# A change to a kernel

A Trainium2 kernel in raw Bass. Each change is traced through the code before it is run; then its result is given, and at the end why.

## The inputs

From the reference program:

~~~python
kernel_name = 'mk_decoder_preln_d2_seqx_r4_e7abf7'
~~~

The reference program's inputs, by name, type and shape:

~~~text
x: float32 [4, 512, 512]
ctx_1024: float32 [4, 512, 256]
L0_attn_in_proj_w: float32 [2048, 512]
L0_attn_conv_w: float32 [1024, 4]
L0_attn_conv_b: float32 [1024]
L0_attn_x_proj_w: float32 [160, 1024]
L0_attn_dt_ln_w: float32 [128]
L0_attn_B_ln_w: float32 [16]
L0_attn_C_ln_w: float32 [16]
L0_attn_dt_proj_w: float32 [1024, 128]
L0_attn_dt_bias: float32 [1024]
L0_attn_A_log: float32 [1024, 16]
L0_attn_D_skip: float32 [1024]
L0_attn_out_proj_w: float32 [512, 1024]
L0_xattn_Wq: float32 [512, 2048]
L0_xattn_Wk: float32 [256, 2048]
L0_xattn_Wv: float32 [256, 2048]
L0_xattn_Wo: float32 [2048, 512]
L0_xattn_gq: float32 [128]
L0_xattn_gk: float32 [128]
L0_ffn_gate_w: float32 [8, 512]
L0_ffn_W: float32 [512, 512]
L0_ffn_atoms: float32 [64, 4096]
L0_ffn_expert_atom_weights: float32 [8, 64]
L0_ffn_importance: float32 [8, 4096]
L0_ffn_mask_idx: int32 [4096]
L1_attn_Wq: float32 [512, 512]
L1_attn_Wk: float32 [512, 512]
L1_attn_Wv: float32 [512, 512]
L1_attn_Wo: float32 [512, 512]
L1_xattn_Wq: float32 [512, 512]
L1_xattn_bq: float32 [512]
L1_xattn_Wk: float32 [256, 512]
L1_xattn_bk: float32 [512]
L1_xattn_Wv: float32 [256, 512]
L1_xattn_bv: float32 [512]
L1_xattn_Wkv_dca: float32 [256, 1024]
L1_xattn_bkv_dca: float32 [1024]
L1_xattn_qn_w: float32 [32]
L1_xattn_qn_b: float32 [32]
L1_xattn_kn_w: float32 [32]
L1_xattn_kn_b: float32 [32]
L1_xattn_kn_dca_w: float32 [32]
L1_xattn_kn_dca_b: float32 [32]
L1_xattn_Wo: float32 [512, 512]
L1_xattn_bo: float32 [512]
L1_ffn_gate_w: float32 [12, 512]
L1_ffn_w1: float32 [12, 64, 512]
L1_ffn_w2: float32 [12, 512, 64]
L1_ffn_w3: float32 [12, 64, 512]
~~~

## The kernel

This version passes the check below. Parts that the changes do not touch are left out, as marked.

~~~python
import math
from contextlib import ExitStack, contextmanager
import numpy as np
import concourse.bass as bass
from concourse import mybir
F32 = mybir.dt.float32
BF16 = mybir.dt.bfloat16
I32 = mybir.dt.int32
U32 = mybir.dt.uint32
ALU = mybir.AluOpType
ACT = mybir.ActivationFunctionType
AX_X = mybir.AxisListType.X
ABSMAX = bass.bass_isa.ReduceOp.absmax
ds = bass.ds
P = 128
NB = 4
S = 512
H = 512
T = NB * S
TT = S // P
HC = H // P
FIRST_SEM = 200
MAGIC = 12582912.0
@contextmanager
def section(nc, *names):
    with ExitStack() as ctx:
        sems = [ctx.enter_context(nc.semaphore(n, num=FIRST_SEM + k)) for k, n in enumerate(names)]
        with nc.Block() as block:
            yield (block, *sems)
        nc.all_engine_barrier(sems_to_clear=range(FIRST_SEM, FIRST_SEM + len(names)))
class Order:
    def __init__(self, eng, sem):
        self.eng, self.sem, self.n = eng, sem, 0
    def after(self, ins):
        ins.then_inc(self.sem, 1)
        self.n += 1
        self.eng.wait_ge(self.sem, self.n)
def flat(ap):
    return ap.rearrange("p a n -> p (a n)")
def spread(ap, n):
    return ap.unsqueeze(1).broadcast_to([ap.shape[0], n, ap.shape[1]])
def along(ap, n):
    return ap.unsqueeze(2).broadcast_to([ap.shape[0], ap.shape[1], n])
def rsqrt(dve, own, r, v, t):
    own.after(dve.tensor_scalar(t.bitcast(I32), v.bitcast(I32), 1, None, ALU.logical_shift_right))
    own.after(dve.tensor_scalar(r.bitcast(I32), t.bitcast(I32), -1.0, float(0x5F3759DF), ALU.mult, ALU.add))
    for _ in range(4):
        own.after(dve.tensor_tensor(t, r, r, ALU.mult))
        own.after(dve.scalar_tensor_tensor(out=t, in0=t, scalar=-0.5, in1=v, op0=ALU.mult, op1=ALU.mult))
        own.after(dve.scalar_tensor_tensor(out=r, in0=t, scalar=1.5, in1=r, op0=ALU.add, op1=ALU.mult))
def constants(nc, ident, identb):
    with section(nc, "const_pool", "const_dve") as (block, s_pool, s_dve):
        @block.gpsimd
        def _(pool):
            pool.memset(ident[:], 0.0).then_inc(s_pool, 1)
            pool.wait_ge(s_pool, 1)
            pool.affine_select(out=ident[:], in_=ident[:], compare_op=ALU.not_equal, fill=1.0, base=0,
                               pattern=[[-1, P]], channel_multiplier=1).then_inc(s_pool, 1)
        @block.vector
# ... lines 60 to 82 stand in the diff
                return xT[:, :, t * P:(t + 1) * P], ps[:, t % R, :].rearrange("p (c t) -> p c t", c=HC)
            @block.vector
            def _(dve):
# ... lines 86 to 92 stand in the diff
                    lo, hi = g * NT // GR, (g + 1) * NT // GR
                    for t in range(lo, hi):
                        ins = dve.bn_stats(st[:, t, :], xa[:, t, :])
                    own.after(ins)
                    for t in range(lo, hi):
                        ins = dve.bn_aggr(mv[:, t, :], st[:, t, :])
                    own.after(ins)
                    own.after(dve.tensor_scalar(rs[:, 0, lo:hi], mv[:, lo:hi, 1], 1e-5, None, ALU.add))
                    rsqrt(dve, own, rs[:, 2, lo:hi], rs[:, 0, lo:hi], rs[:, 1, lo:hi])
                    if quant is not None:
                        own.after(dve.tensor_scalar(rs[:, 2, :], rs[:, 2, :], 1.0 / quant, None, ALU.mult))
                    dve.scalar_tensor_tensor(out=rs[:, 0, lo:hi], in0=mv[:, lo:hi, 0], scalar=-1.0, in1=rs[:, 2, lo:hi],
                                             op0=ALU.mult, op1=ALU.mult).then_inc(s_rs, 1)
                for t in range(NT + 2):
                    if t < NT and quant is not None:
                        rounded(t)
                    if t >= 2 and t - 2 not in by_act:
                        dve.wait_ge(s_tr, t - 1)
                        dve.tensor_copy(*out(t - 2)).then_inc(s_ed, 1)
            @block.scalar
            def _(act):
# ... lines 114 to 138 stand in the diff
S_IN, S_Z, S_U, S_DTLN, S_B, S_C, S_DT, S_Y = 0.05, 0.02, 0.01, 0.02, 0.02, 0.02, 0.01, 0.01
QCH = 2048
PAD = 4
W_IN, W_CONV, W_X, W_DT, W_OUT = range(5)
NG = 2
NCH = NS // NG
TPT = CT
def mamba(nc, A, x_dram, xa, u, gate, owq, dtq, zero, rmw, ident, identb):
    with ExitStack() as ctx:
        def sb(name, shape, dt, c=ctx):
            return c.enter_context(nc.sbuf_tensor(name, shape, dt))
# ... lines 150 to 155 left out
        mx = sb("mx", [P, 8], F32)
# ... lines 157 to 161 left out
        bct = sb("bct", [2 * NS, T], BF16)
        with ExitStack() as c2:
            xwq = sb("xwq", [P, CT, XP], BF16, c2)
            lnw = sb("lnw", [P, XP], F32, c2)
            wq = sb("wq", [P, HC, 2 * DIN], BF16, c2)
            mamba_weights(nc, A, u, gate, dtq, wq, owq, dwq, xwq, cw, cb, dtb, dsk, a_neg, lnw, mx, mxa, winv, wsc, kk, sel)
            hs = sb("hs", [P, CT, NB, PAD + S], BF16, c2)
            with ExitStack() as c3:
                xq = sb("xq", [P, HC, T], BF16, c3)
                table = rmw[0]
                rows = CELLS // 4
# ... lines 173 to 180 left out
def mamba_weights(nc, A, u, gate, dtq, wq, owq, dwq, xwq, cw, cb, dtb, dsk, a_neg, lnw, mx, mxa, winv, wsc, kk, sel):
    raw_in, raw_x, raw_dt, raw_out = raw_weights(u, gate, owq, dtq)
    near = gate[:].rearrange("p c t -> p (c t)").bitcast(F32)[:, 2 * QCH:4 * QCH].rearrange("p (k n) -> p k n", k=2)
    with ExitStack() as ctx:
# ... lines 185 to 188 left out
        with section(nc, "w_ld", "w_ln", "w_mx", "w_mxa", "w_exp", "w_own", "w_pool", "w_inv", "w_near", "w_int",
# ... lines 190 to 192 left out
            def _(sp):
                sp.dma_start(cw[:], A["conv_w"]).then_inc(s_ld, 16)
                sp.dma_start(cb[:], A["conv_b"]).then_inc(s_ld, 16)
                sp.dma_start(dtb[:], A["dt_bias"]).then_inc(s_ld, 16)
                sp.dma_start(dsk[:], A["D_skip"]).then_inc(s_ld, 16)
                sp.dma_start(alog[:], A["A_log"]).then_inc(s_ld, 16)
                sp.wait_ge(s_ld, 80)
            @block.scalar
            def _(act):
                act.dma_start(lnw[:], A["ln_ws"].partition_broadcast(P)).then_inc(s_ln, 16)
                act.wait_ge(s_ln, 16)
                act.wait_ge(s_ld, 80)
                act.activation(a_neg[:], alog[:], ACT.Exp).then_inc(s_exp, 1)
                act.wait_ge(s_inv, 1)
                for i, (w, lo, hi) in enumerate(chunks):
# ... lines 208 to 210 left out
                    act.activation(n, raws[w][:, lo:hi], ACT.Copy, scale=winv[:, w:w + 1], bias=MAGIC).then_inc(s_near, 1)
                    act.wait_ge(s_near, i + 1)
                    act.activation(n, n, ACT.Copy, bias=-MAGIC).then_inc(s_int, 1)
            @block.gpsimd
            def _(pool):
                pool.memset(sel[:], 0.0).then_inc(s_pool, 1)
                pool.wait_ge(s_pool, 1)
                pool.affine_select(out=sel[:], in_=sel[:], compare_op=ALU.not_equal, fill=1.0, base=0,
                                   pattern=[[-1, 2 * NS], [0, P]], channel_multiplier=1)
                pool.wait_ge(s_mx, 1)
                pool.partition_all_reduce(mxa[:], mx[:], P, ABSMAX).then_inc(s_mxa, 1)
            @block.vector
            def _(dve):
                own = Order(dve, s_own)
                own.after(dve.memset(mx[:], 1.0))
                for w in (W_IN, W_X, W_DT, W_OUT, W_CONV):
                    if w == W_CONV:
                        dve.wait_ge(s_ld, 80)
# ... lines 229 to 232 left out
                dve.reciprocal(winv[:], wsc[:]).then_inc(s_inv, 1)
# ... lines 234 to 244 left out
                for i, (w, lo, hi) in enumerate(chunks):
# ... lines 246 to 252 left out
                    dve.tensor_scalar(outs[w][:, lo:hi], n, MAGIC, MAGIC, ALU.add, ALU.subtract).then_inc(s_done, 1)
                dve.wait_ge(s_done, len(chunks))
                dve.tensor_scalar(dsk[:], dsk[:], S_U, None, ALU.mult)
                dve.wait_ge(s_exp, 1)
# ... lines 257 to 263 left out
CPT = 4
def in_proj_conv(nc, xa, xq, wq, hs, u, gate, cw, cb, kk, identb):
# ... lines 266 to 269 left out
    with ExitStack() as ctx:
        ps = ctx.enter_context(nc.psum_tensor("ip_ps", [P, 2, NB * S], F32))
# ... lines 272 to 275 left out
            def _(pool):
                pool.memset(hs[:, :, :, 0:PAD], 0.0)
        with nc.Fori(0, CT // CPT) as turn:
            with section(nc, "ip_mm", "ip_round", "ip_done", "cv_diag_s", "ip_own") as (
# ... lines 280 to 301 left out
                def _(act):
                    for k, (what, i) in enumerate(steps):
# ... lines 304 to 306 left out
                        if what == "conv":
                            ins = act.activation(t[:, k % 2, :], ps[:, k % 2, :], ACT.Silu,
                                                 scale=kk[:, W_CONV:W_CONV + 1], bias=cb[:, ds(turn * CPT + i, 1)])
                        else:
                            ins = act.activation(t[:, k % 2, :], ps[:, k % 2, :], ACT.Copy, scale=kk[:, W_IN:W_IN + 1],
                                                 bias=MAGIC)
# ... lines 313 to 335 left out
def x_proj(nc, u, xwq, bct, dtq, lnw, kk, identb):
    with ExitStack() as ctx:
        def sb(name, shape, dt):
            return ctx.enter_context(nc.sbuf_tensor(name, shape, dt))
        ps = ctx.enter_context(nc.psum_tensor("xp_ps", [P, TT, 512], F32))
# ... lines 341 to 419 left out
def scan(nc, xa, rmw, u, gate, bct, dtq, dwq, dtb, dsk, a_neg, sel, kk, ident):
    with ExitStack() as ctx:
        def sb(name, shape, dt):
            return ctx.enter_context(nc.sbuf_tensor(name, shape, dt))
# ... lines 424 to 434 left out
            def _(dve):
                dve.memset(lift[:, 0:1], 128.0 - MAGIC)
                dve.memset(lift[:, 1:2], 255.0)
                dve.tensor_scalar(dsk[:], dsk[:], 1.0 / (S_U * S_B * S_C), None, ALU.mult)
# ... lines 439 to 447 left out
def scan_prologue(nc, b, ctx, u, gate, bct, dtq, dwq, dtb, sel, kk, bc, v, e, dt, w):
    bp = ctx.enter_context(nc.psum_tensor("bc_ps", [P, 4, S], F32))
    dps = ctx.enter_context(nc.psum_tensor("dt_ps", [P, 4, S], F32))
    with section(nc, "bc_mm", "bc_cp", "dt_mm", "dt_rnd", "dt_t", "dt_v", "dt_av", "dt_e", "dt_ln", "dt_l", "dt_lp",
# ... lines 452 to 454 left out
        def _(pe):
            for j in range(CT):
                if j >= 4:
                    pe.wait_ge(s_rnd, j - 3)
                pe.matmul(dps[:, j % 4, :], dwq[:, j * P:(j + 1) * P], dtq[:, ds(b * S, S)], start=True,
                          stop=True).then_inc(s_dmm, 1)
            for m in range(2 * NS):
                if m >= 4:
                    pe.wait_ge(s_cp, m - 3)
                pe.matmul(bp[:, m % 4, :], sel[:, m, :], bct[:, ds(b * S, S)], start=True, stop=True).then_inc(s_mm, 1)
        @block.scalar
        def _(act):
            for j in range(CT):
                act.wait_ge(s_dmm, j + 1)
                act.activation(v[:, j, :], dps[:, j % 4, :], ACT.Copy, scale=kk[:, W_DT:W_DT + 1],
                               bias=MAGIC).then_inc(s_rnd, 1)
# ... lines 471 to 487 left out
        def _(pool):
            for j in range(CT):
                pool.wait_ge(s_l, j + 1)
                pool.wait_ge(s_ln, j + 1)
                pool.tensor_tensor(dt[:, j, :], dt[:, j, :], w[:, j % 2, :], ALU.add).then_inc(s_lp, 1)
# ... lines 493 to 521 left out
    step = (b * (CT // TPT) + jj) * TPT
# ... lines 523 to 529 left out
        def _(sp):
            for k in range(TPT):
                sp.wait_ge(s_scatter, (step + k + 1) * 16)
                sp.sem_inc(s_go, 1)
# ... lines 534 to 652 left out
        ps = ctx.enter_context(nc.psum_tensor("op_ps", [P, 8, H], F32))
        with section(nc, "op_mm", "op_out", *(f"op_x{b}" for b in range(NB))) as (block, s_mm, s_out, *s_x):
            @block.sync
            def _(sp):
                for b in range(NB):
                    sp.dma_start(xa[:, b * TT:(b + 1) * TT, :], x_dram[:, b * TT:(b + 1) * TT, :]).then_inc(s_x[b], 16)
                for b in range(NB):
                    sp.wait_ge(s_x[b], 16)
            @block.tensor
            def _(pe):
                for t in range(NB * TT):
                    if t >= 8:
                        pe.wait_ge(s_out, t - 7)
                    for c in range(CT):
                        ins = pe.matmul(ps[:, t % 8, :], yq[:, c, t * P:(t + 1) * P], owq[:, c, :],
                                        start=(c == 0), stop=(c == CT - 1))
                    ins.then_inc(s_mm, 1)
            @block.vector
            def _(dve):
                for t in range(NB * TT):
                    if t % TT == 0:
                        dve.wait_ge(s_x[t // TT], 16)
                    dve.wait_ge(s_mm, t + 1)
                    dve.scalar_tensor_tensor(out=xa[:, t, :], in0=ps[:, t % 8, :], scalar=kk[:, W_OUT:W_OUT + 1],
                                             in1=xa[:, t, :], op0=ALU.mult, op1=ALU.add).then_inc(s_out, 1)
# ... lines 678 to 681 left out
def cross0(nc, A, xa, ident):
    with ExitStack() as ctx:
        def sb(name, shape, dt=F32):
            return ctx.enter_context(nc.sbuf_tensor(name, shape, dt))
        xT = sb("c0_xT", [P, HC, T])
        cT = sb("c0_cT", [P, KC, T])
        wq = sb("c0_wq", [P, 2, HC, XD])
        wkv = sb("c0_wkv", [P, 2, KC, 2 * XD])
        wo = sb("c0_wo", [P, 2, H])
# ... lines 691 to 699 left out
        pr = sb("c0_p", [P, TT, S])
        pT = sb("c0_pT", [P, TT, S])
        oT = sb("c0_oT", [P, S])
        sm = sb("c0_sm", [P, 12, TT])
        rk, rqr, ssk, rq, mx, bias, l, rl = (sm[:, i, :] for i in (4, 5, 6, 7, 8, 9, 10, 11))
# ... lines 705 to 708 left out
        ps = ctx.enter_context(nc.psum_tensor("c0_ps", [P, 8, S], F32))
# ... lines 710 to 712 left out
            def _(dve):
                dve.memset(ones[:], 1.0)
                dve.tensor_tensor(gqk[:], g2[:, 0:1], g2[:, 1:2], ALU.mult)
        with nc.Fori(0, XH // TURN) as turn:
            with section(nc, "c0_w1", "c0_w0", "c0_q", "c0_kv", "c0_kT", "c0_ssq", "c0_S", "c0_PT", "c0_O", "c0_y",
# ... lines 718 to 733 left out
                def _(pe):
# ... lines 735 to 756 left out
                    def keys(n):
                        pe.wait_ge(s_ks, n + 1)
                        for j in range(TT):
                            ins = pe.transpose(ps[:, 0, j * P:(j + 1) * P], ks[:, j, :], ident[:])
                        ins.then_inc(s_kT, 1)
# ... lines 762 to 798 left out
                def _(act):
# ... lines 800 to 808 left out
                    def keys(n):
                        act.wait_ge(s_kT, n + 1)
                        act.activation(kT[:], ps[:, 0, :], ACT.Copy).then_inc(s_kTe, 1)
                    project(0)
                    keys(0)
                    for n in range(STEPS):
                        act.wait_ge(s_bias, n + 1)
                        for j in range(TT):
                            ins = act.activation(pr[:, j, :], ps[:, 4 + j, :], ACT.Exp, scale=rq[:, j:j + 1],
                                                 bias=bias[:, j:j + 1], accum_out=l[:, j:j + 1])
# ... lines 819 to 829 left out
                def _(dve):
# ... lines 831 to 843 left out
                    for n in range(STEPS):
# ... lines 845 to 855 left out
                        for j in range(TT):
# ... lines 857 to 859 left out
                            xt = xa[:, b * TT + j, :]
# ... lines 861 to 863 left out
ST = NSP // P
CELLS = H * H
def sparse_table(nc, A, locu, tot, ident, loads):
    with ExitStack() as ctx:
        def sb(name, shape, dt=F32):
            return ctx.enter_context(nc.sbuf_tensor(name, shape, dt))
# ... lines 870 to 875 left out
        wt = sb("sp_wt", [P, ST, NE0])
# ... lines 877 to 889 left out
        with section(nc, "sp_ld", "sp_ldw", "sp_mx", "sp_e", "sp_awn", "sp_tr", "sp_awT", "sp_del", "sp_sig",
# ... lines 891 to 904 left out
            def _(pool):
                pool.iota(spare[:], pattern=[[0, 1]], base=CELLS, channel_multiplier=1,
                          allow_small_or_imprecise_dtypes=True).then_inc(s_sp, 1)
                pool.wait_ge(s_eq, 1)
                pool.affine_select(out=low[:], in_=eq[:], compare_op=ALU.is_gt, fill=0.0, base=0,
                                   pattern=[[0, ST], [-1, P]], channel_multiplier=1).then_inc(s_low, 1)
            @block.scalar
            def _(act):
                act.wait_ge(s_ld, 80)
                act.activation(imp[:], imp[:], ACT.Sigmoid).then_inc(s_sig, 1)
                act.wait_ge(s_mx, 1)
                act.activation(ae[:], aw[:], ACT.Exp, bias=am[:, 1:2], accum_out=am[:, 2:3]).then_inc(s_e, 1)
# ... lines 917 to 930 left out
            def _(dve):
                own = Order(dve, s_own)
                dve.wait_ge(s_ld, 80)
# ... lines 934 to 945 left out
                dve.wait_ge(s_tr, 1)
# ... lines 947 to 951 left out
                dve.wait_ge(s_low, 1)
# ... lines 953 to 961 left out
def experts0(nc, A, table, xa, ident):
    with ExitStack() as ctx:
        def sb(name, shape, dt=F32):
            return ctx.enter_context(nc.sbuf_tensor(name, shape, dt))
        NTT = NB * TT
        xT = sb("e0_xT", [P, HC, T])
        wT = sb("e0_wT", [P, HC, H])
        gw = sb("e0_gw", [P, HC, NE0])
# ... lines 970 to 982 left out
        ps = ctx.enter_context(nc.psum_tensor("e0_ps", [P, 8, H], F32))
        with section(nc, "e0_lgm", "e0_it", "e0_df", "e0_e2", "e0_y", "e0_own") as (
                block, s_lgm, s_it, s_df, s_e2, s_y, s_own):
            @block.gpsimd
            def _(pool):
                pool.iota(it[:], pattern=[[0, NTT], [1, NE0]], base=0, channel_multiplier=0,
                          allow_small_or_imprecise_dtypes=True).then_inc(s_it, 1)
# ... lines 990 to 1004 left out
            def _(act):
                act.wait_ge(s_df, 1)
                act.activation(rw[:, 1, :], rw[:, 0, :], ACT.Exp).then_inc(s_e2, 1)
            @block.vector
            def _(dve):
# ... lines 1010 to 1031 left out
                dve.tensor_tensor(G[:], oh[:, 0], oh[:, 1], ALU.add).then_inc(s_y, NTT)
                for j in range(NTT):
                    dve.wait_ge(s_lgm, j + 2)
                    dve.tensor_tensor(xa[:, j, :], ps[:, j % 7, :], xa[:, j, :], ALU.add).then_inc(s_y, 1)
        with nc.Fori(0, NE0 // 2) as eh:
            with section(nc, "e0_de", "e0_mm", "e0_out") as (block, s_de, s_mm, s_out):
                @block.scalar
                def _(act):
                    for k in range(2):
                        for c in range(HC):
                            src = d[:, c, :].rearrange("p (r e) -> p r e", e=NE0)[:, :, ds(eh * 2 + k, 1)].rearrange("p r a -> p (r a)")
                            act.activation(de[:, k, c, :], src, ACT.Copy).then_inc(s_de, 1)
                @block.tensor
                def _(pe):
                    for k in range(2):
                        for j in range(NTT):
# ... lines 1048 to 1050 left out
                            for c in range(HC):
                                if j == 0:
                                    pe.wait_ge(s_de, k * HC + c + 1)
                                ins = pe.matmul(ps[:, n % 8, :], xT[:, c, j * P:(j + 1) * P], de[:, k, c, :],
# ... lines 1055 to 1057 left out
                def _(dve):
                    for k in range(2):
                        for j in range(NTT):
                            n = k * NTT + j
                            dve.wait_ge(s_mm, n + 1)
                            if n >= NTT:
                                dve.wait_ge(s_out, n - NTT + 1)
                            dve.scalar_tensor_tensor(out=xa[:, j, :], in0=ps[:, n % 8, :],
                                                     scalar=G[:, j, ds(eh * 2 + k, 1)], in1=xa[:, j, :],
                                                     op0=ALU.mult, op1=ALU.add).then_inc(s_out, 1)
HEAD1 = 16
def attn1(nc, A, xa, ident):
# ... lines 1070 to 1177 stand in the diff
LAST = MAIN - (TT - 1) * P
def cross1(nc, A, xa, ident):
    with ExitStack() as ctx:
        def sb(name, shape, dt=F32, c=ctx):
            return c.enter_context(nc.sbuf_tensor(name, shape, dt))
        wo = sb("c1_wo", [P, HC, H])
        xT = sb("c1_xT", [P, HC, T])
        kT = sb("c1_kT", [P, NB, HC, S])
        v = sb("c1_v", [P, NB, TT, H])
        with ExitStack() as c2:
            wq = sb("c1_wq", [P, HC, H], c=c2)
            wkv = sb("c1_wkv", [P, 4, KC, H], c=c2)
            bq = sb("c1_bq", [P, H], c=c2)
            bo = sb("c1_bo", [P, H], c=c2)
            bk = sb("c1_bk", [P, 2, H], c=c2)
            bv = sb("c1_bv", [P, 2, H], c=c2)
            aff = sb("c1_aff", [P, 6], c=c2)
            cT = sb("c1_cT", [P, KC, T], c=c2)
            cl = sb("c1_cl", [P, NB, 2, KC, P], c=c2)
            loads = [(cT[:], A["ctxT"].rearrange("(c p) t -> p c t", p=P)),
                     (wq[:], A["c1_wq"].rearrange("(c p) n -> p c n", p=P)),
                     (wo[:], A["c1_wo"].rearrange("(c p) n -> p c n", p=P)),
# ... lines 1200 to 1209 left out
def qkv1(nc, wq, wkv, bq, bo, bk, bv, aff, xT, cT, cl, kT, v, xa, ident, ctx):
    ps = ctx.enter_context(nc.psum_tensor("q1_ps", [P, 8, S], F32))
# ... lines 1212 to 1219 left out
    with section(nc, "q1_wk", "q1_wq", "q1_cl", "q1_mm", "q1_ev", "q1_sq", "q1_nrm", "q1_T", "q1_te", "q1_own") as (
# ... lines 1221 to 1262 left out
        def _(act):
            def squares(what, b):
                i = TURNS.index((what, b))
                act.wait_ge(s_ev, (UNITS.index((what, b)) + 1) * TT)
# ... lines 1267 to 1269 left out
            def turned(what, b):
                i = TURNS.index((what, b))
                for g in range(HC):
                    act.wait_ge(s_T, i * HC + g + 1)
                    src = ps[:, 4 + g, :]
                    if what == "q":
                        act.activation(xT[:, g, b * S:(b + 1) * S], src, ACT.Identity, scale=aff[:, 0:1],
                                       bias=aff[:, 1:2]).then_inc(s_te, 1)
                    else:
                        act.activation(kT[:, b, g, 0:MAIN], src[:, 0:MAIN], ACT.Identity, scale=aff[:, 2:3],
                                       bias=aff[:, 3:4])
                        act.activation(kT[:, b, g, MAIN:S], src[:, MAIN:S], ACT.Identity, scale=aff[:, 4:5],
                                       bias=aff[:, 5:6]).then_inc(s_te, 1)
# ... lines 1283 to 1290 left out
        def _(pool):
            pool.memset(cl[:, :, 0, :, LAST:P], 0.0)
            pool.memset(cl[:, :, 1, :, 0:LAST], 0.0)
            for b in range(NB):
                end = (b + 1) * S
                pool.tensor_copy(cl[:, b, 0, :, 0:LAST], cT[:, :, end - P:end - DCA])
                ins = pool.tensor_copy(cl[:, b, 1, :, LAST:P], cT[:, :, end - DCA:end])
            ins.then_inc(s_cl, 1)
            for t in range(NB * TT):
                pool.tensor_tensor(xa[:, t, :], xa[:, t, :], bo[:], ALU.add)
        @block.vector
        def _(dve):
            own = Order(dve, s_own)
            def centre(w, n, sig=None):
# ... lines 1305 to 1310 left out
                else:
                    ins.then_inc(sig, 1)
                    dve.wait_ge(sig, 1)
            def taken(what, b):
                n = UNITS.index((what, b))
                if what != "v" and b:
                    dve.wait_ge(s_T, (TURNS.index((what, b)) - 1) * HC)
                for j in range(TT):
                    dve.wait_ge(s_mm, n * TT + j + 1)
                    if what == "q":
                        dst, bias = raws[1][:, j, :], bq[:]
                    elif what == "k":
                        dst, bias = raws[0][:, j, :], bk[:, j // (TT - 1), :]
                    else:
                        dst, bias = v[:, b, j, :], bv[:, j // (TT - 1), :]
                    dve.tensor_tensor(dst, ps[:, j, :], bias, ALU.add).then_inc(s_ev, 1)
# ... lines 1327 to 1346 left out
def heads1(nc, qT, kT, v, wo, xa, ident, ctx):
    RING = 4
    ps = ctx.enter_context(nc.psum_tensor("h1_ps", [P, 8, S], F32))
    pr = ctx.enter_context(nc.sbuf_tensor("h1_p", [P, RING, 2, S], F32))
    pT = ctx.enter_context(nc.sbuf_tensor("h1_pT", [P, 2, 2, TT, P], F32))
    oT = ctx.enter_context(nc.sbuf_tensor("h1_oT", [P, 2, HC, S], F32))
    dc = ctx.enter_context(nc.sbuf_tensor("h1_dc", [P, RING, 2, DCA], F32))
    sm = ctx.enter_context(nc.sbuf_tensor("h1_sm", [P, RING, 4, 2, 2], F32))
    scale = HD ** -0.5
# ... lines 1356 to 1370 left out
    with section(nc, "h1_S", "h1_bias", "h1_exp", "h1_rl", "h1_pd", "h1_T", "h1_ea", "h1_O", "h1_Oe", "h1_Y", "h1_ye",
                 "h1_own") as (block, s_S, s_bias, s_exp, s_rl, s_pd, s_T, s_ea, s_O, s_Oe, s_Y, s_ye, s_own):
        @block.tensor
        def _(pe):
            def scores(s):
                b, g, j, heads = place(s)
                if s >= 2:
                    pe.wait_ge(s_exp, s - 1)
                for i, h in enumerate(heads):
                    rows = slice(h * HD, (h + 1) * HD)
                    ins = pe.matmul(ps[:, 2 * (s % 2) + i, :], qT[rows, g, b * S + j * P:b * S + (j + 1) * P],
                                    kT[rows, b, g, :], start=True, stop=True)
                ins.then_inc(s_S, 1)
# ... lines 1384 to 1392 left out
            def values(s):
# ... lines 1394 to 1426 left out
        def _(act):
# ... lines 1428 to 1431 left out
            for s in range(N + 3):
                if s < N:
# ... lines 1434 to 1437 left out
                    for i in range(2):
                        act.activation(pr[:, q, i, 0:MAIN], ps[:, 2 * (s % 2) + i, 0:MAIN], ACT.Exp, scale=scale,
                                       bias=sm[:, q, 1, 0, i:i + 1], accum_out=sm[:, q, 2, 0, i:i + 1])
# ... lines 1441 to 1451 left out
        def _(dve):
            own = Order(dve, s_own)
            def added(b, j, bank):
                dve.wait_ge(s_Y, b * TT + j + 1)
                xt = xa[:, b * TT + j, :]
                dve.tensor_tensor(xt, ps[:, bank, :], xt, ALU.add).then_inc(s_ye, 1)
# ... lines 1458 to 1484 left out
NTT = NB * TT
def experts1(nc, A, xa, out, ident):
    with ExitStack() as ctx:
        def sb(name, shape, dt=F32, c=ctx):
            return c.enter_context(nc.sbuf_tensor(name, shape, dt))
        xT = sb("e1_xT", [P, HC, T])
        gw = sb("e1_gw", [P, HC, NE1])
# ... lines 1492 to 1501 left out
        ps = ctx.enter_context(nc.psum_tensor("e1_ps", [P, 8, S], F32))
# ... lines 1503 to 1506 left out
        with nc.Fori(0, NB) as g:
            with section(nc, "f1_a", "f1_b", "f1_w", "f1_bs", "f1_ab", "f1_h", "f1_hw", "f1_y", "f1_ye", "f1_out") as (
                    block, s_a, s_b, s_w, s_bs, s_ab, s_h, s_hw, s_y, s_ye, s_out):
                @block.sync
                def _(sp):
                    for j in range(TT):
                        sp.wait_ge(s_ye, j + 1)
                        sp.dma_start(out[:, ds(g * TT + j, 1), :], xa[:, ds(g * TT + j, 1), :]).then_inc(s_out, 16)
                    sp.wait_ge(s_out, 16 * TT)
# ... lines 1516 to 1536 left out
                def _(act):
                    for f in range(FT):
                        act.wait_ge(s_b, f + 1)
                        act.activation(bs[:, f % 2, :], ps[:, 2 + f % 2, :], ACT.Copy).then_inc(s_bs, 1)
                        act.wait_ge(s_ab, f + 1)
                        act.activation(hh[:, f % 2, :], ab[:, f % 2, :], ACT.Silu).then_inc(s_h, 1)
                @block.vector
                def _(dve):
# ... lines 1545 to 1551 left out
                    for j in range(TT):
                        dve.wait_ge(s_y, j + 1)
                        xt = flat(xa[:, ds(g * TT + j, 1), :])
                        dve.tensor_tensor(xt, ps[:, 6 + j % 2, :], xt, ALU.add).then_inc(s_ye, 1)
def route1(nc, gw, WT, sel, xT, ident, ctx):
    def sb(name, shape, dt=F32):
        return ctx.enter_context(nc.sbuf_tensor(name, shape, dt))
    lg = sb("r1_lg", [P, NTT, NE1])
    ex = sb("r1_ex", [P, NTT, NE1])
    sm = sb("r1_sm", [P, 6, NTT])
# ... lines 1562 to 1571 left out
    ps = ctx.enter_context(nc.psum_tensor("r1_ps", [P, 7, S], F32))
    n_all = SLOTS * NTT * NE1
    with section(nc, "r1_lg", "r1_cen", "r1_ex", "r1_it", "r1_tri", "r1_M", "r1_cum", "r1_W", "r1_tr",
# ... lines 1575 to 1593 left out
        def _(pe):
# ... lines 1595 to 1606 left out
            ins.then_inc(s_tr, 1)
        @block.scalar
        def _(act):
            act.wait_ge(s_cen, 1)
            act.activation(ex[:], lg[:], ACT.Exp).then_inc(s_ex, 1)
            act.wait_ge(s_tr, 1)
            act.activation(WT[:].rearrange("e (a t) -> e a t", t=S), ps[0:NE1, 3:7, :], ACT.Copy)
        @block.vector
        def _(dve):
# ... lines 1616 to 1619 left out
            dve.tensor_tensor(lg[:], lg[:], along(sm[:, 0, :], NE1), ALU.subtract).then_inc(s_cen, 1)
# ... lines 1621 to 1655 left out
            dve.tensor_tensor(W[:], M[:, 0:NTT, :], M[:, NTT:2 * NTT, :], ALU.add).then_inc(s_W, 1)
def program(nc, A, out):
    x_dram = A["x"].rearrange("b (j p) c -> p (b j) c", p=P)
    table = nc.dram_tensor("sparse_table", (CELLS + P, NE0), F32, kind="Internal").ap()
    with ExitStack() as ctx:
        ident = ctx.enter_context(nc.sbuf_tensor("ident", [P, P], F32))
# ... lines 1662 to 1672 left out
        xa = ctx.enter_context(nc.sbuf_tensor("xa", [P, NB * TT, H], F32))
        with ExitStack() as c2:
            u = c2.enter_context(nc.sbuf_tensor("u", [P, CT, T], BF16))
            gate = c2.enter_context(nc.sbuf_tensor("gate", [P, CT, T], BF16))
# ... lines 1677 to 1688 left out
                def _(pool):
                    pool.memset(zero[:], 0.0)
# ... lines 1691 to 1696 left out
def _laid_out(inputs):
# ... lines 1698 to 1700 left out
    for n in ("in_proj_w", "x_proj_w", "dt_proj_w", "out_proj_w"):
        d[n + "T"] = c(i["L0_attn_" + n].T)
    for n in ("conv_b", "dt_bias", "D_skip"):
        d[n] = c(i["L0_attn_" + n].reshape(CT, P).T)
# ... lines 1705 to 1708 left out
    d["gqk"] = np.stack([i["L0_xattn_gq"], i["L0_xattn_gk"]], axis=1)
    d["ctxT"] = c(i["ctx_1024"].reshape(T, CC).T)
    d["c0_wq"] = c(i["L0_xattn_Wq"].reshape(HC, P, XH, XD).transpose(2, 1, 0, 3)[again])
    kv = np.stack([i["L0_xattn_Wk"].reshape(KC, P, XH, XD), i["L0_xattn_Wv"].reshape(KC, P, XH, XD)], axis=3)
    d["c0_wkv"] = c(kv.transpose(2, 1, 0, 3, 4).reshape(XH, P, KC, 2 * XD)[again])
    d["c0_wo"] = c(i["L0_xattn_Wo"].reshape(XH, XD, H)[again])
    d["eaw"] = i["L0_ffn_expert_atom_weights"]
    d["atoms"] = i["L0_ffn_atoms"]
    d["importanceT"] = c(i["L0_ffn_importance"].T)
    d["mask_idx"] = i["L0_ffn_mask_idx"]
# ... lines 1719 to 1726 stand in the diff
    k, v = apart(np.concatenate([i["L1_xattn_Wk"], i["L1_xattn_Wv"]], axis=-1))
    kd, vd = i["L1_xattn_Wkv_dca"][:, :H], i["L1_xattn_Wkv_dca"][:, H:]
    d["c1_wkv"] = c(np.stack([k, v, kd, vd]).reshape(4, KC, P, H).transpose(2, 0, 1, 3))
    d["c1_bk"], d["c1_bv"] = (c(x) for x in apart(np.concatenate([i["L1_xattn_bk"], i["L1_xattn_bv"]])))
    d["c1_bkd"], d["c1_bvd"] = c(i["L1_xattn_bkv_dca"][:H]), c(i["L1_xattn_bkv_dca"][H:])
    for n, m in (("wq", "Wq"), ("wo", "Wo"), ("bq", "bq"), ("bo", "bo")):
        d["c1_" + n] = i["L1_xattn_" + m]
    d["c1_aff"] = c(np.stack([np.tile(i["L1_xattn_" + n], HG) for n in ("qn_w", "qn_b", "kn_w", "kn_b", "kn_dca_w",
                                                                        "kn_dca_b")], axis=1))
    d["e1_gwT"] = c(i["L1_ffn_gate_w"].T)
    d["e1_w1T"] = c(i["L1_ffn_w1"].reshape(NE1 * FE, H).T)
    d["e1_w3T"] = c(i["L1_ffn_w3"].reshape(NE1 * FE, H).T)
    d["e1_w2T"] = c(i["L1_ffn_w2"].transpose(0, 2, 1).reshape(NE1 * FE, H))
    return d
def kernel(**inputs):
# ... lines 1742 to 1744 left out
    arrays, A = {}, {}
    for name, a in _laid_out(inputs).items():
        arrays[f"in_{name}_dram"] = a
        A[name] = nc.dram_tensor(f"in_{name}_dram", a.shape, mybir.dt.from_np(a.dtype), kind="ExternalInput").ap()
    out = nc.dram_tensor("out_0_dram", (NB, S, H), F32, kind="ExternalOutput").ap()
# ... lines 1750 to 1752 left out
~~~

## The check

Each version is built for the chip and then run in the instruction-level simulator with its race detector on. The run must end, and the outputs must be finite and agree with the reference within bounds. A version can fail by a data race, a semaphore race, a deadlock, NaN or inf, wrong values, a read of memory that it has not written, or a refusal by the build. The simulator fills memory that was never written with NaN and refuses most reads of bytes that still belong to an earlier tile.

## Change 1, to the kernel above

~~~diff
--- before.py
+++ after.py
@@ -60,23 +60,31 @@
         def _(dve):
             dve.wait_ge(s_pool, 2)
             dve.tensor_copy(identb[:], ident[:])
-def norm_all(nc, tag, xa, xT, ident, quant=None, loads=()):
+def norm_all(nc, tag, xa, xT, ident, quant=None, loads=(), rows=None, gate=None, keep=None):
     NT, R = NB * TT, 4
+    RX = NT if rows is not None or keep is not None else R
     GR = 1 if quant is not None else 2
     by_act = [t for t in range(NT) if (t % 2 if GR == 1 else t < NT // 2)]
     with ExitStack() as ctx:
-        xn = ctx.enter_context(nc.sbuf_tensor(f"xn_{tag}", [P, R, H], F32))
+        xn = keep if keep is not None else ctx.enter_context(nc.sbuf_tensor(f"xn_{tag}", [P, RX, H], F32))
         st = ctx.enter_context(nc.sbuf_tensor(f"st_{tag}", [P, NT, 6], F32))
         mv = ctx.enter_context(nc.sbuf_tensor(f"mv_{tag}", [P, NT, 2], F32))
         rs = ctx.enter_context(nc.sbuf_tensor(f"rs_{tag}", [P, 3, NT], F32))
         ps = ctx.enter_context(nc.psum_tensor(f"nps_{tag}", [P, R, H], F32))
         with section(nc, f"nm_xn_{tag}", f"nm_tr_{tag}", f"nm_own_{tag}", f"nm_rs_{tag}", f"nm_ap_{tag}",
-                     f"nm_ea_{tag}", f"nm_ed_{tag}", f"nm_ld_{tag}") as (
-                block, s_xn, s_tr, s_own, s_rs, s_ap, s_ea, s_ed, s_ld):
+                     f"nm_ea_{tag}", f"nm_ed_{tag}", f"nm_ld_{tag}", f"nm_gw_{tag}", f"nm_row_{tag}") as (
+                block, s_xn, s_tr, s_own, s_rs, s_ap, s_ea, s_ed, s_ld, s_gw, s_row):
             @block.sync
             def _(sp):
+                if gate is not None:
+                    sp.dma_start(gate[0][:], gate[1]).then_inc(s_gw, 16)
                 for dst, src in loads:
                     sp.dma_start(dst, src).then_inc(s_ld, 16)
+                if rows is not None:
+                    for t in range(NT):
+                        sp.wait_ge(s_xn, t + 1)
+                        sp.dma_start(rows[t * P:(t + 1) * P, :], xn[:, t, :]).then_inc(s_row, 16)
+                    sp.wait_ge(s_row, 16 * NT)
                 if loads:
                     sp.wait_ge(s_ld, 16 * len(loads))
             def out(t):
@@ -86,7 +94,7 @@
                 own = Order(dve, s_own)
                 def rounded(t):
                     dve.wait_ge(s_ap, t + 1)
-                    v = xn[:, t % R, :]
+                    v = xn[:, t % RX, :]
                     own.after(dve.tensor_scalar(v, v, -128.0, 127.0, ALU.max, ALU.min))
                     dve.tensor_scalar(v, v, MAGIC, MAGIC, ALU.add, ALU.subtract).then_inc(s_xn, 1)
                 for g in range(GR):
@@ -114,25 +122,41 @@
                 for t in range(NT + 2):
                     if t < NT:
                         act.wait_ge(s_rs, t * GR // NT + 1)
-                        if t >= R:
-                            act.wait_ge(s_tr, t - R + 1)
-                        act.activation(xn[:, t % R, :], xa[:, t, :], ACT.Identity, scale=rs[:, 2, t:t + 1],
+                        if t >= RX:
+                            act.wait_ge(s_tr, t - RX + 1)
+                        act.activation(xn[:, t % RX, :], xa[:, t, :], ACT.Identity, scale=rs[:, 2, t:t + 1],
                                        bias=rs[:, 0, t:t + 1]).then_inc(s_ap if quant is not None else s_xn, 1)
                     if t - 2 in by_act:
                         act.wait_ge(s_tr, t - 1)
                         act.activation(*out(t - 2), ACT.Copy).then_inc(s_ea, 1)
             @block.tensor
             def _(pe):
+                def copied(t):
+                    if t in by_act:
+                        pe.wait_ge(s_ea, by_act.index(t) + 1)
+                    else:
+                        pe.wait_ge(s_ed, len([k for k in range(t + 1) if k not in by_act]))
+                def logits(t):
+                    gw, _, lps = gate
+                    ne = gw.shape[2]
+                    if t == 0:
+                        pe.wait_ge(s_gw, 16)
+                    copied(t)
+                    for c in range(HC):
+                        pe.matmul(lps[:, t * ne:(t + 1) * ne], xT[:, c, t * P:(t + 1) * P], gw[:, c, :],
+                                  start=(c == 0), stop=(c == HC - 1))
                 for t in range(NT):
                     if t >= R:
-                        if t - R in by_act:
-                            pe.wait_ge(s_ea, by_act.index(t - R) + 1)
-                        else:
-                            pe.wait_ge(s_ed, len([k for k in range(t - R + 1) if k not in by_act]))
+                        copied(t - R)
                     pe.wait_ge(s_xn, t + 1)
                     for c in range(HC):
-                        ins = pe.transpose(ps[:, t % R, c * P:(c + 1) * P], xn[:, t % R, c * P:(c + 1) * P], ident[:])
+                        ins = pe.transpose(ps[:, t % R, c * P:(c + 1) * P], xn[:, t % RX, c * P:(c + 1) * P], ident[:])
                     ins.then_inc(s_tr, 1)
+                    if gate is not None and t >= 3:
+                        logits(t - 3)
+                if gate is not None:
+                    for t in range(NT - 3, NT):
+                        logits(t)
 DIN, RK, NS, KW = 1024, 128, 16, 4
 CT = DIN // P
 XP = RK + 2 * NS
@@ -1070,108 +1094,125 @@
     with ExitStack() as ctx:
         def sb(name, shape, dt=F32):
             return ctx.enter_context(nc.sbuf_tensor(name, shape, dt))
-        w = {n: sb(f"a1_{n}", [P, HC, H]) for n in ("wq", "wk", "wv", "wo")}
+        w = {n: sb(f"a1_{n}", [P, HC, H]) for n in ("wq", "wk", "wvT", "wo")}
         xT = sb("a1_xT", [P, HC, T])
-        xs = sb("a1_xs", [P, HC, S])
-        q = sb("a1_q", [P, TT, H])
-        k = sb("a1_k", [P, TT, H])
-        vT = sb("a1_vT", [P, HC, S])
-        pr = sb("a1_p", [P, HC, H])
-        pT = sb("a1_pT", [P, HC, H])
-        o = sb("a1_o", [P, HC, S])
-        sm = sb("a1_sm", [P, 4, HC])
-        mx, bias, l, rl = (sm[:, i, :] for i in range(4))
-        norm_all(nc, "a1", xa, xT, ident, loads=[
-            (w[n][:], A[f"a1_{n}"].rearrange("(c p) n -> p c n", p=P)) for n in ("wq", "wk", "wv", "wo")])
-        with nc.Fori(0, NB) as b:
-            with ExitStack() as c2:
-                ps = c2.enter_context(nc.psum_tensor("a1_ps", [P, 8, S], F32))
-                with section(nc, "a1_mq", "a1_mk", "a1_mv", "a1_mS", "a1_mT", "a1_mO", "a1_mY", "a1_qe", "a1_ke",
-                             "a1_ve", "a1_bias", "a1_exp", "a1_Ta", "a1_Td", "a1_Oe", "a1_own", "a1_sxs") as (
-                        block, s_mq, s_mk, s_mv, s_mS, s_mT, s_mO, s_mY, s_qe, s_ke, s_ve, s_bias, s_exp, s_Ta, s_Td,
-                        s_Oe, s_own, s_xs):
-                    @block.tensor
-                    def _(pe):
-                        for bank, wt, sig in ((0, "wq", s_mq), (4, "wk", s_mk)):
-                            for j in range(TT):
-                                pe.wait_ge(s_xs, j + 1)
-                                for c in range(HC):
-                                    ins = pe.matmul(ps[:, bank + j, :], xs[:, c, j * P:(j + 1) * P], w[wt][:, c, :],
-                                                    start=(c == 0), stop=(c == HC - 1))
-                                ins.then_inc(sig, 1)
-                        for f in range(HC):
-                            pe.wait_ge(s_qe, f + 1)
-                            for c in range(HC):
-                                ins = pe.matmul(ps[:, f, :], w["wv"][:, c, f * P:(f + 1) * P], xs[:, c, :],
-                                                start=(c == 0), stop=(c == HC - 1))
-                            ins.then_inc(s_mv, 1)
-                        pe.wait_ge(s_ke, TT)
-                        for e in range(HC):
-                            for j in range(TT):
-                                ins = pe.matmul(ps[:, 4 + e, :], q[:, j, e * P:(e + 1) * P], k[:, j, :],
-                                                start=(j == 0), stop=(j == TT - 1))
-                            ins.then_inc(s_mS, 1)
-                        for f in range(HC):
-                            pe.wait_ge(s_ve, f + 1)
-                            for e in range(HC):
-                                if f == 0:
-                                    pe.wait_ge(s_exp, e + 1)
-                                ins = pe.transpose(ps[:, f, e * P:(e + 1) * P], pr[:, e, f * P:(f + 1) * P], ident[:])
-                            ins.then_inc(s_mT, 1)
-                        for e in range(HC):
-                            for f in range(HC):
-                                if e == 0:
-                                    pe.wait_ge(s_Ta if f % 2 else s_Td, f // 2 + 1)
-                                ins = pe.matmul(ps[:, 4 + e, :], pT[:, f, e * P:(e + 1) * P], vT[:, f, :],
-                                                start=(f == 0), stop=(f == HC - 1))
-                            ins.then_inc(s_mO, 1)
-                        for j in range(TT):
-                            for e in range(HC):
-                                if j == 0:
-                                    pe.wait_ge(s_Oe, e + 1)
-                                ins = pe.matmul(ps[:, j, :], o[:, e, j * P:(j + 1) * P], w["wo"][:, e, :],
-                                                start=(e == 0), stop=(e == HC - 1))
-                            ins.then_inc(s_mY, 1)
-                    @block.scalar
-                    def _(act):
-                        for j in range(TT):
-                            act.wait_ge(s_mq, j + 1)
-                            act.activation(q[:, j, :], ps[:, j, :], ACT.Copy).then_inc(s_qe, 1)
-                        for f in range(HC):
-                            act.wait_ge(s_mv, f + 1)
-                            act.activation(vT[:, f, :], ps[:, f, :], ACT.Copy).then_inc(s_ve, 1)
-                        for e in range(HC):
-                            act.wait_ge(s_bias, e + 1)
-                            act.activation(pr[:, e, :], ps[:, 4 + e, :], ACT.Exp, scale=HEAD1 ** -0.5,
-                                           bias=bias[:, e:e + 1], accum_out=l[:, e:e + 1]).then_inc(s_exp, 1)
-                        for f in (1, 3):
-                            act.wait_ge(s_mT, f + 1)
-                            act.activation(pT[:, f, :], ps[:, f, :], ACT.Copy).then_inc(s_Ta, 1)
-                    @block.vector
-                    def _(dve):
-                        own = Order(dve, s_own)
-                        for j in range(TT):
-                            dve.tensor_copy(xs[:, :, j * P:(j + 1) * P], xT[:, :, ds(b * S + j * P, P)]).then_inc(s_xs, 1)
-                        for j in range(TT):
-                            dve.wait_ge(s_mk, j + 1)
-                            dve.tensor_copy(k[:, j, :], ps[:, 4 + j, :]).then_inc(s_ke, 1)
-                        for e in range(HC):
-                            dve.wait_ge(s_mS, e + 1)
-                            own.after(dve.tensor_reduce(mx[:, e:e + 1], ps[:, 4 + e, :], AX_X, ALU.max))
-                            dve.tensor_scalar(bias[:, e:e + 1], mx[:, e:e + 1], -(HEAD1 ** -0.5), None,
-                                              ALU.mult).then_inc(s_bias, 1)
-                        dve.wait_ge(s_exp, HC)
-                        own.after(dve.reciprocal(rl, l))
-                        for f in (0, 2):
-                            dve.wait_ge(s_mT, f + 1)
-                            dve.tensor_copy(pT[:, f, :], ps[:, f, :]).then_inc(s_Td, 1)
-                        for e in range(HC):
-                            dve.wait_ge(s_mO, e + 1)
-                            dve.tensor_scalar(o[:, e, :], ps[:, 4 + e, :], rl[:, e:e + 1], None, ALU.mult).then_inc(s_Oe, 1)
-                        for j in range(TT):
-                            dve.wait_ge(s_mY, j + 1)
-                            xt = flat(xa[:, ds(b * TT + j, 1), :])
-                            dve.tensor_tensor(xt, ps[:, j, :], xt, ALU.add)
+        xn = sb("a1_xn", [P, NB * TT, H])
+        mats = sb("a1_mats", [P, 2, 2, HC, H])
+        wor = sb("a1_wor", [P, 2, HC, H])
+        sm = sb("a1_sm", [P, 2, 4, HC])
+        norm_all(nc, "a1", xa, xT, ident, keep=xn, loads=[
+            (w[n][:], A[f"a1_{n}"].rearrange("(c p) n -> p c n", p=P)) for n in ("wq", "wk", "wvT", "wo")])
+        ps = ctx.enter_context(nc.psum_tensor("a1_ps", [P, 8, S], F32))
+        gram, keyed, prob, zed, vo = (mats[:, :, i] for i in (0, 1, 0, 1, 0))
+        with section(nc, "a1_mG", "a1_G", "a1_tr", "a1_low", "a1_mU", "a1_U", "a1_mS", "a1_bias", "a1_exp", "a1_wr", "a1_mZ",
+                     "a1_Z", "a1_mV", "a1_V", "a1_mY", "a1_ye", "a1_own") as (
+                block, s_mG, s_G, s_tr, s_low, s_mU, s_U, s_mS, s_bias, s_exp, s_wr, s_mZ, s_Z, s_mV, s_V, s_mY, s_ye, s_own):
+            @block.tensor
+            def _(pe):
+                def product(b, m, lhs, rhs, sig, lo=0):
+                    for c in range(HC):
+                        ins = pe.matmul(ps[:, 4 * (b % 2) + m, lo:S], lhs(c), rhs(c), start=(c == 0), stop=(c == HC - 1))
+                    ins.then_inc(sig, 1)
+                def grams(b):
+                    for m in range(HC):
+                        if b >= 2:
+                            pe.wait_ge(s_ye, (b - 2) * HC + m + 1)
+                        product(b, m, lambda j: xn[:, b * TT + j, m * P:(m + 1) * P],
+                                lambda j: xn[:, b * TT + j, m * P:S], s_mG, m * P)
+                def mirrored(b):
+                    for m in range(1, HC):
+                        for c in range(m):
+                            pe.wait_ge(s_G, b * HC + c + 1)
+                            ins = pe.transpose(ps[:, 4 * (b % 2) + m, c * P:(c + 1) * P],
+                                               gram[:, b % 2, c, m * P:(m + 1) * P], ident[:])
+                        ins.then_inc(s_tr, 1)
+                def keys(b):
+                    pe.wait_ge(s_G, (b + 1) * HC)
+                    pe.wait_ge(s_low, (b + 1) * (HC - 1))
+                    for m in range(HC):
+                        product(b, m, lambda c: gram[:, b % 2, c, m * P:(m + 1) * P], lambda c: w["wk"][:, c, :], s_mU)
+                def scores(b):
+                    for m in range(HC):
+                        pe.wait_ge(s_U, (b + 1) * HC)
+                        product(b, m, lambda c: w["wq"][:, c, m * P:(m + 1) * P], lambda c: keyed[:, b % 2, c, :], s_mS)
+                def weighed(b):
+                    pe.wait_ge(s_exp, (b + 1) * HC)
+                    pe.wait_ge(s_wr, (b + 1) * HC)
+                    for m in range(HC):
+                        product(b, m, lambda c: prob[:, b % 2, c, m * P:(m + 1) * P], lambda c: wor[:, b % 2, c, :], s_mZ)
+                def values(b):
+                    pe.wait_ge(s_Z, (b + 1) * HC)
+                    for m in range(HC):
+                        product(b, m, lambda c: w["wvT"][:, c, m * P:(m + 1) * P], lambda c: zed[:, b % 2, c, :], s_mV)
+                def outputs(b):
+                    pe.wait_ge(s_V, (b + 1) * HC)
+                    for m in range(HC):
+                        t = b * S + m * P
+                        product(b, m, lambda c: xT[:, c, t:t + P], lambda c: vo[:, b % 2, c, :], s_mY)
+                for b0 in range(0, NB, 2):
+                    for step in (grams, mirrored, keys, scores, weighed, values, outputs):
+                        for b in (b0, b0 + 1):
+                            step(b)
+            @block.scalar
+            def _(act):
+                def copies(b, out, done, sig, lo=lambda m: 0):
+                    for m in range(HC):
+                        act.wait_ge(done, b * HC + m + 1)
+                        act.activation(out[:, b % 2, m, lo(m):S], ps[:, 4 * (b % 2) + m, lo(m):S], ACT.Copy).then_inc(sig, 1)
+                def exps(b):
+                    for m in range(HC):
+                        act.wait_ge(s_bias, b * HC + m + 1)
+                        act.activation(prob[:, b % 2, m, :], ps[:, 4 * (b % 2) + m, :], ACT.Exp, scale=HEAD1 ** -0.5,
+                                       bias=sm[:, b % 2, 1, m:m + 1], accum_out=sm[:, b % 2, 2, m:m + 1]).then_inc(s_exp, 1)
+                for b0 in range(0, NB, 2):
+                    for b in (b0, b0 + 1):
+                        copies(b, gram, s_mG, s_G, lambda m: m * P)
+                    for b in (b0, b0 + 1):
+                        exps(b)
+                    for b in (b0, b0 + 1):
+                        copies(b, zed, s_mZ, s_Z)
+            @block.vector
+            def _(dve):
+                own = Order(dve, s_own)
+                def mirrored(b):
+                    for m in range(1, HC):
+                        dve.wait_ge(s_tr, b * (HC - 1) + m)
+                        dve.tensor_copy(gram[:, b % 2, m, 0:m * P], ps[:, 4 * (b % 2) + m, 0:m * P]).then_inc(s_low, 1)
+                def copies(b, out, done, sig):
+                    for m in range(HC):
+                        dve.wait_ge(done, b * HC + m + 1)
+                        dve.tensor_copy(out[:, b % 2, m, :], ps[:, 4 * (b % 2) + m, :]).then_inc(sig, 1)
+                def maxima(b):
+                    mx, bias = sm[:, b % 2, 0, :], sm[:, b % 2, 1, :]
+                    for m in range(HC):
+                        dve.wait_ge(s_mS, b * HC + m + 1)
+                        own.after(dve.tensor_reduce(mx[:, m:m + 1], ps[:, 4 * (b % 2) + m, :], AX_X, ALU.max))
+                        dve.tensor_scalar(bias[:, m:m + 1], mx[:, m:m + 1], -(HEAD1 ** -0.5), None, ALU.mult).then_inc(s_bias, 1)
+                def scaled(b):
+                    l, rl = sm[:, b % 2, 2, :], sm[:, b % 2, 3, :]
+                    dve.wait_ge(s_exp, (b + 1) * HC)
+                    own.after(dve.reciprocal(rl, l))
+                    if b >= 2:
+                        dve.wait_ge(s_mZ, (b - 1) * HC)
+                    for m in range(HC):
+                        dve.tensor_scalar(wor[:, b % 2, m, :], w["wo"][:, m, :], rl[:, m:m + 1], None, ALU.mult).then_inc(s_wr, 1)
+                def added(b):
+                    for m in range(HC):
+                        dve.wait_ge(s_mY, b * HC + m + 1)
+                        xt = xa[:, b * TT + m, :]
+                        dve.tensor_tensor(xt, ps[:, 4 * (b % 2) + m, :], xt, ALU.add).then_inc(s_ye, 1)
+                for b0 in range(0, NB, 2):
+                    for b in (b0, b0 + 1):
+                        mirrored(b)
+                    for b in (b0, b0 + 1):
+                        copies(b, keyed, s_mU, s_U)
+                    for b in (b0, b0 + 1):
+                        maxima(b)
+                        scaled(b)
+                    for b in (b0, b0 + 1):
+                        copies(b, vo, s_mV, s_V)
+                    for b in (b0, b0 + 1):
+                        added(b)
 NH1, HD, DCA = 16, 32, 16
 MAIN = S - DCA
 HG = P // HD
@@ -1719,8 +1760,9 @@
     d["mask_idxT"] = c(i["L0_ffn_mask_idx"].reshape(ST, P).T)
     d["e0_gwT"] = c(i["L0_ffn_gate_w"].T)
     d["e0_wT"] = c(i["L0_ffn_W"].T)
-    for n in ("q", "k", "v", "o"):
+    for n in ("q", "k", "o"):
         d["a1_w" + n] = i["L1_attn_W" + n]
+    d["a1_wvT"] = c(i["L1_attn_Wv"].T)
     def apart(x):
         x = x.reshape(x.shape[:-1] + (NH1, 2, HD))
         return x[..., 0, :].reshape(x.shape[:-3] + (H,)), x[..., 1, :].reshape(x.shape[:-3] + (H,))
~~~

### Trace

1. The diff, hunk by hunk.
- `norm_all` head: new arguments `rows`, `gate`, `keep`; `RX`; `xn` may be the caller's tensor; semaphores `s_gw`, `s_row` (202 + 6, 7 onward, ten in all).
- `rounded`: slot `t % RX`.
- ScalarE and TensorE loops of `norm_all`: `xn` slot and reuse wait use `RX`; `copied` factored out; `logits` added.
- `attn1`: rewritten. New SBUF `xn`, `mats`, `wor`, `sm`, `wvT`; 8 PSUM banks in two halves `4 * (b % 2)`; one section with 17 semaphores, no `Fori`.
- `_laid_out`: `a1_wvT` replaces `a1_wv`.

2. `norm_all`. Callers without `keep` get `RX = R = 4`, as before; `rows` and `gate` are None in the printed call. With `keep=xn`, `RX = 16`: each tile has its own slot, `t >= RX` never holds, and no reuse wait is needed. `copied(t - R)` is the old PSUM wait. The ten semaphores are numbers 200 to 209 (this corrects step 1); `attn1` uses 200 to 216, below 256. The section barrier orders `xn`, `xT` and the weights before `attn1`'s section.

3. Space per partition in `attn1`: `xa` 32 KiB, `w` 32, `xT` 32, `xn` 32, `mats` 2·2·4·512·4 B = 32 KiB, `wor` 16, small tensors about 2. Total near 178 KiB, far below 208. `a1_ps` is allocated after `norm_all` has released its PSUM; 8 banks fit.

4. Algebra. Old: S = qᵀk = Wqᵀ(xnᵀxn)Wk. New: `gram` = xnᵀxn, `keys` gives G·Wk (G symmetric), `scores` gives Wqᵀ·keyed. Old output: xn·Wv·Pᵀ·diag(rl)·Wo. New: `wor` = diag(rl)·Wo with row e = m·128+p scaled by `rl[:, m]`; `weighed` gives Z = Pᵀ·wor; `values` with lhsT `wvT` [f, c] gives Wv·Z; `outputs` gives xn·vo. The forms agree. The lambdas are called inside `product` at once, so `m` and `t` are current.

5. Aliases: `gram`, `prob`, `vo` share `mats[:, b%2, 0]`; `keyed`, `zed` share index 1.
- `prob` over `gram`: exp waits `s_bias` ← `s_mS` ← `scores`, issued after `keys`. The Trainium skill page "PSUM — Partial Sum Buffer" states that matmuls start and complete in program order, so `keys` is done.
- `vo` over `prob`: the copy waits `s_mV`, after `weighed` on TensorE.
- `zed` over `keyed`: waits `s_mZ`, after `scores`.
- b=2 `gram` over `vo` of b=0: waits `s_mG` 9, after `outputs(0)` on TensorE.
- b=2 `keyed` over `zed`: after `values(0)`.
Each overwrite has a chain behind it.

6. Unwritten reads of `gram`: ScalarE writes row block m, columns m·128..512; VectorE `mirrored` fills 0..m·128 for m=1..3. The transposes read `gram[c, m*P:(m+1)*P]` with c<m, inside the upper part, after `s_G >= b*HC + c + 1`. `keys(b)` waits `s_G` (b+1)·4 and `s_low` (b+1)·3. Fully written.

7. PSUM reuse across steps, half b%2.
- `keys` after `s_G`, `s_low`: all readers done.
- `scores` waits `s_U` (b+1)·4; `weighed` waits `s_exp` (b+1)·4, and each exp follows its reduce through `s_bias`, so VectorE and ScalarE never read one bank of `scores` together.
- `values` waits `s_Z`; `outputs` waits `s_V`.
- `grams(2)`, m=0: `s_ye >= 1`, the add of b=0, m=0 on bank 0; `grams(3)`, m=3: `s_ye >= 8`, bank 7. Matching.

8. `mirrored(b)` on TensorE writes bank `4*(b%2) + m`, columns c·128..(c+1)·128. Does it wait until ScalarE has copied that same bank? Its only wait is `pe.wait_ge(s_G, b * HC + c + 1)` with c < m. ScalarE's copy of bank m raises `s_G` to b·4+m+1.
- b=0, m=1, c=0: wait `s_G >= 1` (bank 0 copied). The transpose writes bank 1, columns 0..128. ScalarE's copy of bank 1, columns 128..512, gives `s_G = 2`, which is not waited for.
- b=0, m=3: highest wait `s_G >= 3`; copy of bank 3 gives 4.
- b=1, m=1: wait `s_G >= 5` (bank 4 copied); the transpose writes bank 5, whose copy gives 6. ScalarE starts that copy as soon as its copy of bank 4 is dispatched and `s_mG >= 6` holds.
No earlier TensorE wait covers it: before `mirrored(0)` there is none for b<2, and for b=2 the `s_ye` waits concern the previous pair's adds. The columns are disjoint, but both accesses span all 128 partitions of one bank. The same Trainium skill page states that two engines on one bank and quadrant collide even at disjoint columns, and that PSUM must be guarded by bank rather than by address. A TensorE write and a ScalarE read of one bank stand unordered.

9. The follow-on read: VectorE `mirrored` reads bank m, columns 0..m·128, after `s_tr >= b*3 + m`. That chain carries only `s_G >= b*4 + m`, so this read is also unordered with ScalarE's read of bank m; the page counts read against read as a collision too.

10. The transpose clears the bank's written-bits, not data; the next write to the bank is a `start=True` group in `keys`, so no sum is lost.

11. `sm` and `wor`. `bias` for b=2 overwrites b=0's after `s_mS` 9, downstream of `weighed(0)` and so of `s_exp >= 4`. `l` is rewritten by exp b=2 after `s_bias`, which VectorE raises after its `own.after(reciprocal)` of b=0. `rl` for b=2 is written after waits that follow `s_wr`. `wor` rewrite waits `s_mZ >= (b-1)*4`: b=2 gives 4, b=3 gives 8, the last `weighed` product of b−2.

12. Deadlock and counts. VectorE order mirrored, keyed, maxima(0), scaled(0), maxima(1), scaled(1); `scaled(0)` needs `s_exp >= 4`, which needs only `s_bias` 1..4, already issued. ScalarE's `zed` copies need `s_mZ`, which needs `s_wr`, reachable. Each semaphore has one incrementing engine, so every wait is met by a single sequence of increments. No cycle appears.

13. Weighing. Space, algebra, aliases, counts and liveness close. The open finding is steps 8 and 9: the first transpose of `mirrored(0)` writes bank 1 with nothing ordering it against ScalarE's copy out of bank 1, on every schedule of the semaphores, and it recurs for every b and m. The remaining doubt is only whether the detector flags a same-bank conflict at disjoint columns; the check lists PSUM bank conflicts among data races. The forecast is a data race at that transpose.

Verdict before the run: it fails with a data race (chance of passing: 17 in 100).

### Result

The version failed with a data race.

~~~text
PsumBankConflict: PSUM bank conflict (core 0): PE WRITE(a1_ps) and the earlier Activation READ(a1_ps) both use PSUM bank 1, partitions 0-31, and nothing orders them: the earlier instruction is Activation instruction #2081 and engine PE is only synchronized with Activation instructions through #2080.
Prior Instruction I-11779 : ACT Activation wait:S[a1_mG]>=2 out=[dt.float32@a1_mats_set+640:[[8192, 128], [1, 384]]] in=[dt.float32@a1_ps_set+640:[[4096, 128], [1, 384]], 0, 1, 0] func=ActivationFunctionType.Copy  update:S[a1_G]++1
Current Instruction I-11327 :  PE Matmult wait:S[a1_G]>=1 out=[dt.float32@a1_ps_set+512:[[4096, 128], [1, 128]]] in=[dt.float32@ident_set:[[128, 128], [1, 128]], dt.float32@a1_mats_set+128:[[8192, 128], [1, 128]]] start_tensor_calc=True stop_tensor_calc=True is_transpose=True tile_size=(128, 128) tile_position=(0, 0)  update:S[a1_tr]++1
~~~

## Trying a fix

Step 8 found this: for `b=0`, `m=1`, the transposing Matmult waits `S[a1_G]>=1`, Activation #2080, yet writes bank 1, which #2081 reads. `mirrored` on TensorE must wait for bank `m`'s own copy, count `b * HC + m + 1`; that also orders step 9's VectorE read.

~~~diff
--- before.py
+++ after.py
@@ -1122,6 +1122,6 @@
                 def mirrored(b):
                     for m in range(1, HC):
+                        pe.wait_ge(s_G, b * HC + m + 1)
                         for c in range(m):
-                            pe.wait_ge(s_G, b * HC + c + 1)
                             ins = pe.transpose(ps[:, 4 * (b % 2) + m, c * P:(c + 1) * P],
                                                gram[:, b % 2, c, m * P:(m + 1) * P], ident[:])
~~~

One wait before each row's transposes covers copies 0 to `m`, so both the source blocks and the target bank are ready, and `s_tr` carries that order to VectorE. The copies need only `s_mG` from products issued earlier, so no cycle arises; the highest count, `(b + 1) * HC`, is reached. No space is added. The remaining risk is a hidden later fault, such as the rounding of the reassociated products. Chance of passing: 88 in 100.

The patched version passed the check.

The run confirms that the build accepts the patch and that the check finds no conflict, deadlock or wrong value in it; it was not run on a chip. The patch cures the fault: the order added is exactly the one missing. The overlap that it removes, that of row `m`'s transposes with ScalarE's copy of bank `m`, is the fault itself, and the patch keeps all of the rewrite. VectorE's read needed no edit of its own.

## Why change 1 failed

The deciding rule is in the Trainium skill page "PSUM — Partial Sum Buffer": two engines on one bank and quadrant collide even at disjoint columns. The old `attn1` kept to it with `pe.wait_ge(s_ve, f + 1)`, which counted the copy out of the bank that its transposes wrote.

By that page a chip would be harmed when the two accesses overlap in time: `PSUM_COLLISION` is raised and the colliding read mostly returns wrong data (not run).

The trace in hindsight. Step 8 decided it, and step 9's second conflict was never reached (not run); the patched version's wait closes it as well. One detail in step 1 was false, the base and the "onward" in "202 + 6, 7 onward": `FIRST_SEM` is 200, so `s_gw` and `s_row` are 200 + 8 and 200 + 9, the last of the range 200 to 209 that step 2 gave. The doubt in step 13 is settled: the checker flags a same-bank conflict at disjoint columns. Step 13 was wrong that the check lists PSUM bank conflicts among data races: the printed check says only "a data race", and it is the result that counts the conflict as one. Step 2's claim about other callers holds although their calls are left out, since the diff changes none of them and the earlier `norm_all` had no `keep` or `rows` to pass. Step 3's total left out any tensors in omitted lines; the run shows that the build accepted the space.

To carry over. Where TensorE writes free columns of a PSUM bank that ScalarE or VectorE is still evacuating, check that the wait counts the copy out of the destination bank, not only the copies that produce the source operands.
